# A change to a kernel

A Trainium2 kernel in Tile. Each change is traced through the code before it is run; then its result is given, and at the end why.

## The inputs

From the reference program:

~~~python
kernel_name = 'mk_adj_preln_d2_adj_64_8a1050'
~~~

The reference program's inputs, by name, type and shape:

~~~text
x: float32 [4096, 64]
adj: float32 [4096, 4096]
L0_gnn_weight: float32 [64, 64]
L0_gnn_bias: float32 [64]
L1_gnn_weight: float32 [64, 64]
L1_gnn_bias: float32 [64]
~~~

## The kernel

This version passes the check below. Parts that the changes do not touch are left out, as marked.

~~~python
import math
from contextlib import ExitStack
import numpy as np
import concourse.bass as bass
import concourse.tile as tile
from concourse import mybir
from concourse.masks import make_identity, make_lower_triangular
from concourse._compat import with_exitstack
F32 = mybir.dt.float32
BF16 = mybir.dt.bfloat16
F8 = mybir.dt.float8e4
AF = mybir.ActivationFunctionType
ALU = mybir.AluOpType
AX = mybir.AxisListType
PSUM = bass.MemoryType.PSUM
P = 128
LN_EPS = 1e-5
MIN_NORM = 1e-15
DEG_MIN = 1e-8
MAX_NEIGH = 100.0
CLIP2 = 2.0 * math.atanh(float(np.float32(1.0 - 1e-5)))
HALF_CLIP2 = float(np.float32(CLIP2 / 2.0))
CLIP2 = 2.0 * HALF_CLIP2
U_MIN = 2e-4
U_SLOPE = 2.0 * (2.0 / 3.0 - 8.0 / 15.0 * U_MIN)
Y_MIN = 2.0 ** -24
B_MIN = 1e-7
LN_SHIFT = 34
LN2 = math.log(2.0)
BIG = 128.0
W_SHIFT = 26
I32 = mybir.dt.int32
F8W = mybir.dt.float8e5
QB = 8
GRP = 16
CAND = 24
ELL = 8
EXTRA = 8
TAILW = CAND - ELL + EXTRA
SUB = 40
REST = 64
TB = 2
MAXT = 3
ROW1 = 4096.0
W8_SHIFT = 15
MAX_DEG = 30
TANH_LOW = 0.09
TANH_C = [-1 / 3, 2 / 15, -17 / 315, 62 / 2835, -1382 / 155925, 21844 / 6081075]
TANH_TOP = 20.0
# ... lines 50 to 60 left out
):
    nc = tc.nc
    N, D = x.shape
    NB = N // P
    SB = 4
    SW = SB * P
    NS = NB // SB
    DA = D + 2
    x_v = x.rearrange("(b p) c -> p b c", p=P)
    out_v = out.rearrange("(b p) c -> p b c", p=P)
    const = ctx.enter_context(tc.tile_pool(name="const", bufs=1))
    maskp = ctx.enter_context(tc.tile_pool(name="mask", bufs=1))
    vp = ctx.enter_context(tc.tile_pool(name="vp", bufs=1, space=bass.MemoryType.DRAM))
    nc.scalar.preload_act_table_set("natural_log_exp_and_others")
    ident = const.tile([P, P], F32, name="ident")
    make_identity(nc, ident)
    ones = const.tile([P, P], F32, name="ones")
    nc.vector.memset(ones, 1.0)
    shp_c = const.tile([P, 1], F32, name="shp_c")
    nc.vector.memset(shp_c, 0.5 * LN_SHIFT * LN2)
    shm_c = const.tile([P, 1], F32, name="shm_c")
    nc.vector.memset(shm_c, -0.5 * LN_SHIFT * LN2)
    low_c = const.tile([P, 1], F32, name="low_c")
    nc.vector.memset(low_c, U_SLOPE * U_MIN)
    one_deg = const.tile([P, D + 3], BF16, name="one_deg")
    nc.vector.memset(one_deg, 0.0)
    nc.vector.memset(one_deg[:, D + 2 : D + 3], 1.0)
    ident_b = const.tile([P, P], BF16, name="ident_b")
    nc.vector.tensor_copy(ident_b, ident)
    w0_sb = const.tile([D, D], F32, name="w0_sb")
    nc.scalar.dma_start(out=w0_sb, in_=w0)
    w1_sb = const.tile([D, D], F32, name="w1_sb")
    nc.scalar.dma_start(out=w1_sb, in_=w1)
    b0_sb = const.tile([P, D], F32, name="b0_sb")
    nc.scalar.dma_start(out=b0_sb, in_=b0.partition_broadcast(P))
    b1_sb = const.tile([P, D], F32, name="b1_sb")
    nc.scalar.dma_start(out=b1_sb, in_=b1.partition_broadcast(P))
    def cols(t, n=D):
        return t.unsqueeze(2).to_broadcast([t.shape[0], t.shape[1], n])
    def layernorm_relu(pool, xin, h, sq):
        mean = pool.tile([P, NB], F32, name="ln_mean")
        ve = pool.tile([P, NB], F32, name="ln_ve")
        r = pool.tile([P, NB], F32, name="ln_r")
        t = pool.tile([P, NB], F32, name="ln_t")
        nc.vector.tensor_reduce(mean, xin, AX.X, ALU.add)
        nc.vector.tensor_scalar(mean, mean, 1.0 / D, None, ALU.mult)
        nc.vector.tensor_tensor(h, xin, cols(mean), ALU.subtract)
        nc.scalar.activation(sq, h, AF.Square)
        nc.vector.tensor_reduce(ve, sq, AX.X, ALU.add)
# ... lines 110 to 115 left out
        nc.vector.tensor_tensor(r, r, t, ALU.mult)
        nc.vector.scalar_tensor_tensor(h, h, 0.0, cols(r), ALU.max, ALU.mult)
    masks = [maskp.tile([P, NB, SW], F8, name=f"mask{s}") for s in range(NS)]
    v_dram = vp.tile([N, D], F32, name="v_dram")
    with ExitStack() as l0:
        keep = l0.enter_context(tc.tile_pool(name="keep", bufs=1))
        hb = keep.tile([P, NB, DA + 1], F32, name="hb")
        lhs = keep.tile([DA, N], F32, name="lhs")
        bv = keep.tile([P, NB], F32, name="bv")
        ab = keep.tile([P, NB], F32, name="ab")
        rb = keep.tile([P, NB], F32, name="rb")
        sg = keep.tile([P, NB], F32, name="sg")
        nsg = keep.tile([P, NB], F32, name="nsg")
        kap = keep.tile([P, NB], F32, name="kap")
        with tc.tile_pool(name="prep", bufs=1) as prep, tc.tile_pool(
            name="prep_ps", bufs=2, space=PSUM
        ) as pps:
            xin = prep.tile([P, NB, D], F32, name="xin")
            nc.sync.dma_start(out=xin, in_=x_v)
            h = prep.tile([P, NB, D], F32, name="h")
            sq = prep.tile([P, NB, D], F32, name="sq")
            x2 = prep.tile([P, NB], F32, name="x2")
# ... lines 138 to 140 left out
            nc.vector.tensor_scalar(bv, x2, -1.0, 1.0, ALU.mult, ALU.add)
            nc.vector.tensor_scalar(ab, bv, -1.0, None, ALU.mult)
            nc.vector.scalar_tensor_tensor(ab, bv, B_MIN, ab, ALU.max, ALU.max)
            nc.vector.reciprocal(rb, ab)
            nc.vector.tensor_scalar(sg, bv, 0.0, 2.0, ALU.is_ge, ALU.mult)
            nc.vector.tensor_scalar(sg, sg, -1.0, None, ALU.add)
            nc.vector.tensor_scalar(nsg, sg, -HALF_CLIP2, None, ALU.mult)
            nc.vector.tensor_scalar(kap, bv, MIN_NORM, 0.5, ALU.max, ALU.mult)
            nc.vector.tensor_tensor(kap, kap, rb, ALU.mult)
            nc.vector.tensor_tensor(hb[:, :, 0:D], h, cols(rb), ALU.mult)
            nc.vector.tensor_tensor(hb[:, :, D : D + 1], x2.unsqueeze(2), rb.unsqueeze(2), ALU.mult)
            nc.vector.tensor_copy(hb[:, :, D + 1 : D + 2], rb.unsqueeze(2))
            nc.vector.memset(hb[:, :, DA : DA + 1], 0.0)
            for g in range(NS):
                tp = pps.tile([P, SW], F32, name="tp")
# ... lines 156 to 158 left out
        adjp = l0.enter_context(tc.tile_pool(name="adjp", bufs=4))
        work = l0.enter_context(tc.tile_pool(name="work", bufs=4))
        work3 = l0.enter_context(tc.tile_pool(name="work3", bufs=3))
        work2 = l0.enter_context(tc.tile_pool(name="work2", bufs=2))
        side = l0.enter_context(tc.tile_pool(name="side", bufs=2))
        fin = l0.enter_context(tc.tile_pool(name="fin", bufs=1))
        ps_u = l0.enter_context(tc.tile_pool(name="ps_u", bufs=2, space=PSUM))
        ps_a = l0.enter_context(tc.tile_pool(name="ps_a", bufs=2, space=PSUM))
        ps_g = l0.enter_context(tc.tile_pool(name="ps_g", bufs=2, space=PSUM))
        ps_m = l0.enter_context(tc.tile_pool(name="ps_m", bufs=2, space=PSUM))
        def group(s):
            hb2 = fin.tile([P, SB, DA], F32, name="hb2")
# ... lines 171 to 174 left out
            tp = ps_m.tile([P, SW], F32, name="mi")
            for k in range(SB):
                nc.tensor.transpose(tp[0:DA, bass.ts(k, P)], hb2[:, k, :], ident)
            rhs = side.tile([DA, SW], F32, name="rhs")
            nc.scalar.copy(rhs, tp[0:DA, :])
            sp = ps_m.tile([P, SW], F32, name="mi")
            for k in range(SB):
                dg = fin.tile([P, P], F32, name="dg")
# ... lines 183 to 185 left out
            sgb = side.tile([P, SW], BF16, name="sgb")
            nc.scalar.copy(sgb, sp)
            return {
                "rhs": rhs,
                "sgb": sgb,
                "g": ps_g.tile([P, SW], F32, name="g"),
            }
        def load(s, j):
            a_sb = adjp.tile([P, SB, P], F32, name="a_sb")
            nc.sync.dma_start(
                out=a_sb,
                in_=adj[bass.ts(s, SW), bass.ts(j, P)].rearrange("(b p) f -> p b f", p=P),
            )
            return a_sb
        def distance(t):
            j, gr = t["j"], t["gr"]
            u_ps = ps_u.tile([P, SW], F32, name="u_ps")
# ... lines 203 to 205 left out
            t["u"] = u = work.tile([P, SW], F32, name="u")
            t["q"] = q = work3.tile([P, SW], F32, name="q")
            t["d"] = d = work3.tile([P, SW], F32, name="d")
            t["r"] = r = work.tile([P, SW], F32, name="r")
# ... lines 210 to 216 left out
        def sum_roots(t):
            nc.gpsimd.tensor_tensor(t["u"], t["u"], t["q"], ALU.add)
        def arcsinh(t):
            nc.scalar.activation(t["u"], t["u"], AF.Ln, bias=1.0, scale=2.0)
        def clip(t):
            j, u, q = t["j"], t["u"], t["q"]
            nc.vector.tensor_scalar(
                q, t["gr"]["sgb"], nsg[:, j : j + 1], HALF_CLIP2, ALU.mult, ALU.add
            )
            nc.vector.scalar_tensor_tensor(u, u, CLIP2, q, ALU.min, ALU.max)
        def weigh_edges(t):
            nc.gpsimd.tensor_tensor(t["r"], t["u"], t["r"], ALU.mult)
            nc.gpsimd.tensor_tensor(t["r"], t["r"], t["d"], ALU.add)
        def transpose(t):
            a_ps = ps_a.tile([P, SW], BF16, name="a_ps")
            upper = t["a"].bitcast(BF16)
            for k in range(SB):
                nc.tensor.transpose(a_ps[:, bass.ts(k, P)], upper[:, k, 1 : 2 * P : 2], ident_b)
            nc.scalar.activation(masks[t["s"]][:, t["j"], :], a_ps, AF.Copy, saturate=False)
        def aggregate(t):
            s, j, r = t["s"], t["j"], t["r"]
            at = masks[s][:, j, :]
            g = t["gr"]["g"][0 : DA + 1, :]
            nc.tensor.matmul(g, lhsT=one_deg, rhs=at, start=(j == 0), stop=False)
            nc.vector.tensor_tensor(r, at, r, ALU.mult)
            nc.tensor.matmul(g, lhsT=hb[:, j, :], rhs=r, start=False, stop=(j == NB - 1))
        def finish(s, gr):
            bs = bass.ts(s, SB)
            gs = fin.tile([DA + 1, SW], F32, name="gs")
            nc.scalar.copy(gs, gr["g"][0 : DA + 1, :])
            gp = ps_m.tile([P, SW], F32, name="mi")
# ... lines 248 to 250 left out
            gc = fin.tile([P, SB, DA + 1], F32, name="gc")
            nc.vector.tensor_copy(gc, gpv)
            kd = fin.tile([P, SB], F32, name="kd")
            av = fin.tile([P, SB], F32, name="av")
            dt = fin.tile([P, SB], F32, name="dt")
            tmp = fin.tile([P, SB, D], F32, name="tmp")
# ... lines 257 to 259 left out
            nc.vector.reciprocal(kd, dt)
            nc.vector.tensor_tensor(kd, kd, kap[:, bs], ALU.mult)
            nc.vector.tensor_tensor(tmp, hb[:, bs, 0:D], gc[:, :, 0:D], ALU.mult)
            nc.vector.tensor_reduce(dt, tmp, AX.X, ALU.add)
            nc.vector.tensor_tensor(dt, dt, ab[:, bs], ALU.mult)
            nc.vector.tensor_tensor(
                av.unsqueeze(2), gc[:, :, D : D + 1], gc[:, :, D + 1 : D + 2], ALU.add
            )
            nc.vector.scalar_tensor_tensor(av, dt, -2.0, av, ALU.mult, ALU.add)
            nc.vector.tensor_tensor(av, av, ab[:, bs], ALU.mult)
            nc.vector.tensor_tensor(tmp, hb[:, bs, 0:D], cols(av), ALU.mult)
            agg = gc[:, :, 0:D]
            nc.vector.tensor_tensor(agg, agg, cols(bv[:, bs]), ALU.mult)
            nc.vector.tensor_tensor(tmp, agg, tmp, ALU.subtract)
            nc.vector.tensor_tensor(tmp, tmp, cols(kd), ALU.mult)
            tp = ps_m.tile([P, SW], F32, name="mi")
            for k in range(SB):
                nc.tensor.transpose(tp[0:D, bass.ts(k, P)], tmp[:, k, :], ident)
            at = fin.tile([DA + 1, SW], F32, name="gs")
            nc.scalar.copy(at[0:D, :], tp[0:D, :])
            tr = ps_m.tile([P, SW], F32, name="mi")
# ... lines 281 to 297 left out
        for n in range(len(tiles) + 3):
            if n < len(tiles):
                s, j = tiles[n]
                gr = group(s) if j == 0 else live[n - 1]["gr"]
                live[n] = {"s": s, "j": j, "gr": gr, "a": load(s, j)}
            with tc.manual_schedule():
# ... lines 304 to 320 left out
    l1 = ctx.enter_context(tc.tile_pool(name="l1", bufs=1))
    x1 = l1.tile([P, NB, D], F32, name="x1")
    sup = l1.tile([P, NB, 2 * D], BF16, name="sup")
    sup3 = l1.tile([P, NB, D], BF16, name="sup3")
    tri_f = l1.tile([P, P], F32, name="tri_f")
    make_lower_triangular(nc, tri_f, val=1.0, diag=False)
    nc.vector.scalar_tensor_tensor(tri_f, ident, -BIG, tri_f, ALU.mult, ALU.add)
    before = l1.tile([P, P], BF16, name="before")
    nc.vector.tensor_copy(before, tri_f)
    rest = l1.tile([P, P], BF16, name="rest")
    nc.vector.tensor_scalar(rest, tri_f, -1.0, 1.0, ALU.mult, ALU.add)
    w_c = l1.tile([P, 1], F32, name="w_c")
    nc.vector.memset(w_c, -(BIG + W_SHIFT) * LN2)
    pair = l1.tile([P, D], F32, name="pair")
    nc.vector.tensor_tensor(pair, ident[:, 0:D], ident[:, D : 2 * D], ALU.add)
    rows = l1.tile([P, NB], mybir.dt.int32, name="rows")
    nc.gpsimd.iota(rows, pattern=[[P, NB]], base=0, channel_multiplier=1)
    with tc.tile_pool(name="mid", bufs=1) as mid, tc.tile_pool(name="mid2", bufs=2) as mid2, tc.tile_pool(
        name="mid_ps", bufs=2, space=PSUM
    ) as mps:
        nc.sync.dma_start(out=x1, in_=x_v)
        h = mid.tile([P, NB, D], F32, name="h1")
        sq = mid.tile([P, NB, D], F32, name="sq1")
        vn = mid.tile([P, NB], F32, name="vn")
        th = mid.tile([P, NB], F32, name="th")
        v_all = mid.tile([P, NB, D], F32, name="v_all")
# ... lines 347 to 359 left out
        nc.vector.tensor_tensor(th, th, vn, ALU.mult)
        nc.vector.tensor_tensor(sq, v_all, cols(th), ALU.mult)
        nc.vector.tensor_tensor(x1, x1, sq, ALU.add)
        layernorm_relu(mid, x1, h, sq)
        for g in range(NS):
            bs = bass.ts(g, SB)
            tp = mps.tile([P, SW], F32, name="tp1")
            for k in range(SB):
                nc.tensor.transpose(tp[0:D, bass.ts(k, P)], h[:, g * SB + k, :], ident)
            ht = mid2.tile([D, SW], F32, name="ht")
            nc.scalar.copy(ht, tp[0:D, :])
            sp = mps.tile([P, SB, D], F32, name="sp1")
# ... lines 372 to 375 left out
            res = mid2.tile([P, SB, D], F32, name="res")
# ... lines 377 to 383 left out
    wk = ctx.enter_context(tc.tile_pool(name="wk", bufs=8))
    fk = ctx.enter_context(tc.tile_pool(name="fk", bufs=2))
    def write(s, o_ps, pool):
        bs = bass.ts(s, SB)
        ot = fk.tile([P, SW], F32, name="ot")
        nc.scalar.mul(ot, o_ps, 2.0**W_SHIFT)
        rp = pool.tile([P, SW], F32, name=f"t{s % 4}")
# ... lines 391 to 395 left out
        o_sb = fk.tile([P, SB, D], F32, name="o_sb")
        nc.vector.tensor_tensor(o_sb, rpv, x1[:, bs, :], ALU.add)
        nc.sync.dma_start(out=out_v[:, bs, :], in_=o_sb)
    for half in range(2):
        with tc.tile_pool(name=f"ps_t{half}", bufs=1, space=PSUM) as ps_t, tc.tile_pool(
            name=f"ps_o{half}", bufs=1, space=PSUM
        ) as ps_o:
            groups = range(half * 4, half * 4 + 4)
            t_ps = {s: ps_t.tile([P, SW], F32, name=f"t{s % 4}") for s in groups}
            o_ps = {s: ps_o.tile([P, SW], F32, name=f"o{s % 4}") for s in groups}
# ... lines 406 to 419 left out
            with tc.manual_schedule():
                prev = None
                for j in reversed(range(NB)):
# ... lines 423 to 434 left out
                    for s in groups:
                        ws[s] = wk.tile([P, SW], BF16, name="w")
# ... lines 437 to 462 left out
):
    nc = tc.nc
    N, D = x.shape
    NB = N // P
    NQ = NB // QB
    QR = QB * P
    DT = D + 1
    UC = 512
    NU = N // UC
    NG = N // GRP
    GB = P // GRP
    NSL = 2 * ELL + MAXT * TB
    SB = 4
    SW = SB * P
    x_v = x.rearrange("(b p) c -> p b c", p=P)
    out_v = out.rearrange("(b p) c -> p b c", p=P)
    dram = ctx.enter_context(tc.tile_pool(name="dram", bufs=1, space=bass.MemoryType.DRAM))
    tab_d = dram.tile([N, DT], F32, name="tab_d")
    hp_d = dram.tile([N, 3 * DT], BF16, name="hp_d")
    tl_d = [dram.tile([QB, P, TAILW], F32, name=f"tl_d{q}") for q in range(NQ)]
    ta_d = [dram.tile([P, SUB], F32, name=f"ta_d{q}") for q in range(NQ)]
    flag_d = dram.tile([1, 1], I32, name="flag_d")
    def by_rows(t):
        return t.rearrange("(b p) c -> p b c", p=P)
    with ExitStack() as fast:
        fast.enter_context(tc.block(name="lists", schedule_with_timeline_sim=True))
        const = fast.enter_context(tc.tile_pool(name="const", bufs=1))
        maskp = fast.enter_context(tc.tile_pool(name="mask", bufs=1))
        nc.scalar.preload_act_table_set("natural_log_exp_and_others")
        ident = const.tile([P, P], F32, name="ident")
        make_identity(nc, ident)
        ident_b = const.tile([P, P], BF16, name="ident_b")
        nc.vector.tensor_copy(ident_b, ident)
        shp_c = const.tile([P, 1], F32, name="shp_c")
        nc.vector.memset(shp_c, 0.5 * LN_SHIFT * LN2)
        shm_c = const.tile([P, 1], F32, name="shm_c")
        nc.vector.memset(shm_c, -0.5 * LN_SHIFT * LN2)
        w_c = const.tile([P, 1], F32, name="w_c")
        nc.vector.memset(w_c, (W8_SHIFT - BIG) * LN2)
        b0_sb = const.tile([P, D], F32, name="b0_sb")
        nc.scalar.dma_start(out=b0_sb, in_=b0.partition_broadcast(P))
        b1_sb = const.tile([P, D], F32, name="b1_sb")
        nc.scalar.dma_start(out=b1_sb, in_=b1.partition_broadcast(P))
        w0_sb = const.tile([D, D], F32, name="w0_sb")
        nc.scalar.dma_start(out=w0_sb, in_=w0)
        w1_sb = const.tile([D, D], F32, name="w1_sb")
        nc.scalar.dma_start(out=w1_sb, in_=w1)
        before = const.tile([P, P], BF16, name="before")
        rest = const.tile([P, P], BF16, name="rest_b")
        part_i = const.tile([P, 1], I32, name="part_i")
        nc.gpsimd.iota(part_i, pattern=[[0, 1]], base=0, channel_multiplier=1)
        grp_i = const.tile([P, 1], I32, name="grp_i")
        nc.vector.tensor_scalar(grp_i, part_i, 4, None, ALU.logical_shift_right)
        grp = const.tile([P, 1], F32, name="grp")
        nc.vector.tensor_copy(grp, grp_i)
        col8_i = const.tile([P, GB], I32, name="col8_i")
        nc.gpsimd.iota(col8_i, pattern=[[1, GB]], base=0, channel_multiplier=0)
        gm = const.tile([P, GB], F32, name="gm")
        nc.vector.tensor_scalar(gm, col8_i, grp, None, ALU.is_equal)
        pw_i = const.tile([P, 1], I32, name="pw_i")
# ... lines 523 to 525 left out
        pk = const.tile([P, GB], BF16, name="pk")
        nc.vector.tensor_scalar(pk, gm, pw_i.bitcast(F32), None, ALU.mult)
        gn = const.tile([1, 2 * NG], BF16, name="gn")
        ones_r = const.tile([1, P], BF16, name="ones_r")
        nc.vector.memset(ones_r, 1.0)
        ones_c = const.tile([P, 1], F32, name="ones_c")
        nc.vector.memset(ones_c, 1.0)
        row_b = const.tile([P, 1], F32, name="row_b")
        nc.vector.tensor_copy(row_b, part_i)
        nc.vector.tensor_scalar(row_b, row_b, ROW1, ROW1 - 1.0, ALU.mult, ALU.add)
        row128 = const.tile([P, P], F32, name="row128")
        full = const.tile([P, NQ, 6], F32, name="full")
        nc.vector.memset(full, 0.0)
        bv = const.tile([P, NB], F32, name="bv")
        kap = const.tile([P, NB], F32, name="kap")
        srb = const.tile([P, NB], F32, name="srb")
        deg = const.tile([P, NB], F32, name="deg")
        ell_v = const.tile([P, NB, ELL], F32, name="ell_v")
        ell_i = const.tile([P, NB, ELL], I32, name="ell_i")
        tail_i = const.tile([P, NB, TB], I32, name="tail_i")
        tail_r = const.tile([P, NB, TB], F32, name="tail_r")
        acc = const.tile([P, NB, D], F32, name="acc")
        nc.vector.memset(acc, 0.0)
        def cols(t, n=D):
            return t.unsqueeze(2).to_broadcast([t.shape[0], t.shape[1], n])
        def layernorm_relu(pool, xin, h, sq):
            nb = xin.shape[1]
            mean = pool.tile([P, nb], F32, name="ln_mean")
            ve = pool.tile([P, nb], F32, name="ln_ve")
            r = pool.tile([P, nb], F32, name="ln_r")
            t = pool.tile([P, nb], F32, name="ln_t")
            nc.vector.tensor_reduce(mean, xin, AX.X, ALU.add)
            nc.vector.tensor_scalar(mean, mean, 1.0 / D, None, ALU.mult)
            nc.vector.tensor_tensor(h, xin, cols(mean), ALU.subtract)
            nc.scalar.activation(sq, h, AF.Square)
            nc.vector.tensor_reduce(ve, sq, AX.X, ALU.add)
# ... lines 562 to 567 left out
            nc.vector.tensor_tensor(r, r, t, ALU.mult)
            nc.vector.scalar_tensor_tensor(h, h, 0.0, cols(r), ALU.max, ALU.mult)
        def tanh_over(pool, s):
            rn, n, th, p = (pool.tile(list(s.shape), F32, name=f"th_{k}") for k in "rntp")
# ... lines 572 to 594 left out
        masks = [maskp.tile([P, NB + 1, QR], F8, name=f"mask{q}") for q in range(NQ)]
        adjp = fast.enter_context(tc.tile_pool(name="adjp", bufs=4))
        lst = fast.enter_context(tc.tile_pool(name="lst", bufs=1))
        prep = fast.enter_context(tc.tile_pool(name="prep", bufs=1))
        late2 = masks[NQ - 2].bitcast(F32).rearrange("p b c -> p (b c)")[:, 16 * QR // 4 :]
        gn_i = late2[0:1, 0 : 2 * NG].bitcast(I32)
        nc.gpsimd.iota(gn_i, pattern=[[0, 2], [1, NG]], base=0, channel_multiplier=0)
        nc.vector.tensor_copy(gn, gn_i)
        row_i = late2[:, 2 * NG : 2 * NG + P].bitcast(I32)
        nc.gpsimd.iota(row_i, pattern=[[1, P]], base=1, channel_multiplier=0)
        nc.vector.tensor_copy(row128, row_i)
# ... lines 606 to 611 left out
        def part(at, n):
            return late[:, at : at + NB * n].rearrange("p (b c) -> p b c", c=n)
        xin = part(0, D)
        nc.sync.dma_start(out=xin, in_=x_v)
        tab = part(NB * D, DT)
        sq = part(NB * (D + DT), D)
        x2 = prep.tile([P, NB], F32, name="x2")
        ab = prep.tile([P, NB], F32, name="ab")
        sg = prep.tile([P, NB], F32, name="sg")
        h = tab[:, :, 1:DT]
        layernorm_relu(prep, xin, h, sq)
        nc.scalar.activation(sq, h, AF.Square)
        nc.vector.tensor_reduce(x2, sq, AX.X, ALU.add)
        nc.vector.tensor_scalar(bv, x2, -1.0, 1.0, ALU.mult, ALU.add)
        nc.vector.tensor_scalar(ab, bv, -1.0, None, ALU.mult)
        nc.vector.scalar_tensor_tensor(ab, bv, B_MIN, ab, ALU.max, ALU.max)
        nc.vector.reciprocal(ab, ab)
        nc.vector.tensor_scalar(kap, bv, MIN_NORM, 0.5, ALU.max, ALU.mult)
        nc.vector.tensor_tensor(kap, kap, ab, ALU.mult)
        nc.vector.tensor_scalar(sg, bv, 0.0, 2.0, ALU.is_ge, ALU.mult)
        nc.vector.scalar_tensor_tensor(srb, sg, -1.0, ab, ALU.add, ALU.mult)
        nc.vector.tensor_copy(tab[:, :, 0], srb)
        nc.sync.dma_start(out=by_rows(tab_d), in_=tab)
        hp = masks[NQ - 2].bitcast(BF16).rearrange("p b c -> p (b c)")[:, 0 : NB * 3 * DT]
        hp = hp.rearrange("p (b n c) -> p b n c", n=3, c=DT)
        for n in range(3):
            nc.vector.tensor_copy(hp[:, :, n, :], tab)
# ... lines 639 to 641 left out
        gp = fast.enter_context(tc.tile_pool(name="gp", bufs=2))
        blk = fast.enter_context(tc.tile_pool(name="blk", bufs=1))
        blk2 = fast.enter_context(tc.tile_pool(name="blk2", bufs=2))
        mid = fast.enter_context(tc.tile_pool(name="mid", bufs=1))
        ps_a = fast.enter_context(tc.tile_pool(name="ps_a", bufs=2, space=PSUM))
        ps_w = fast.enter_context(tc.tile_pool(name="ps_w", bufs=1, space=PSUM))
        ps_t = fast.enter_context(tc.tile_pool(name="ps_t", bufs=1, space=PSUM))
        ps_o = fast.enter_context(tc.tile_pool(name="ps_o", bufs=1, space=PSUM))
        ps_s = fast.enter_context(tc.tile_pool(name="ps_s", bufs=1, space=PSUM))
        ps_m = fast.enter_context(tc.tile_pool(name="ps_m", bufs=1, space=PSUM))
        EARLY = {"tail_rows":30,"differ":30,"weigh":30,"total":30,"total_tail":30,"ell_lists":30,"tail_split":20,"tail_first":20,"tail_second":20,"gather":30,"fetch":30}
        st = {}
        groups = [(0, 8), (8, 8), (16, 8), (24, 4), (28, 4)]
        def load(rb, n):
            a_ps = ps_a.tile([P, 2, SB, P], BF16, name="a_ps")
            for m in range(2):
                a_sb = adjp.tile([P, UC], F32, name="a_sb")
# ... lines 659 to 670 left out
        def pack(rb, n):
            q, b = divmod(rb, QB)
            if n == 0 and rb % 2 == 0:
                st["words"] = ps_w.tile([P, 2, NG], F32, name="words")
                nc.tensor.matmul(
                    st["words"].rearrange("p k g -> p (k g)"), lhsT=ones_r, rhs=gn,
                    start=True, stop=True,
                )
            words = st["words"]
            for j in range(2 * SB * n, 2 * SB * n + 2 * SB):
                nc.tensor.matmul(
# ... lines 682 to 688 left out
        def fetch_words(rb):
            st["wsb"] = lst.tile([P, 2, NG], F32, name="wsb")
            nc.scalar.copy(st["wsb"], st["words"])
        def search(rb):
            q, b = divmod(rb, QB)
            if b == 0:
                st["cand", q] = lst.tile([P, QB, CAND], F32, name="cand")
            src = st["wsb"][:, rb % 2, :]
            for r in range(CAND // 8):
                top = st["cand", q][:, b, r * 8 : r * 8 + 8]
                nc.vector.max(out=top, in_=src)
                if r < CAND // 8 - 1:
                    nc.vector.match_replace(
                        out=src, in_to_replace=top, in_values=src, imm_value=0.0
                    )
        def ell_lists(rb):
            q, b = divmod(rb, QB)
            w = st["cand", q][:, b : b + 2, 0:ELL]
            r2 = slice(rb, rb + 2)
            ci = lst.tile([P, 2, ELL], I32, name="ci2")
            e = lst.tile([P, 2, ELL], I32, name="e2")
            kk = lst.tile([P, 2, ELL], F32, name="kk2")
            t = lst.tile([P, 2, ELL], F32, name="t2")
            nc.vector.tensor_copy(ci, w)
            nc.vector.tensor_scalar(
                ci, ci, NG - 1, 4, ALU.bitwise_and, ALU.logical_shift_left
            )
            nc.vector.tensor_scalar(e, w.bitcast(I32), 23, None, ALU.logical_shift_right)
            nc.vector.tensor_scalar(kk, e, -134.0, None, ALU.add)
            nc.vector.tensor_tensor(t, kk, ci, ALU.add)
            nc.vector.scalar_tensor_tensor(ell_v[:, r2], kk, 0.0, t, ALU.is_gt, ALU.mult)
            nc.vector.tensor_scalar(ell_i[:, r2], ell_v[:, r2], -1.0, 0.0, ALU.add, ALU.max)
        def tail_split(q):
            cand = st["cand", q]
            fl = full[:, q, :]
            bs = bass.ts(q, QB)
            nc.vector.tensor_reduce(fl[:, 0:1], cand[:, :, CAND - 1], AX.X, ALU.max)
            nc.vector.tensor_scalar(fl[:, 0:1], fl[:, 0:1], 1.0 / NG, None, ALU.mult)
            NC = QB * CAND
            scr = mid.tile([P, 6 * NC], F32, name="scr")
            gf, e, p = (scr[:, n * NC : (n + 1) * NC].bitcast(I32) for n in range(3))
            v3 = scr[:, 3 * NC :].rearrange("p (a n b) -> p a n b", a=QB, n=3)
            w = cand.rearrange("p a b -> p (a b)")
            nc.vector.tensor_copy(gf, w)
            nc.vector.tensor_scalar(
                gf, gf, NG - 1, 4, ALU.bitwise_and, ALU.logical_shift_left
            )
            kk = e.bitcast(F32)
            t = p.bitcast(F32)
            for n in range(3):
                wi = w.bitcast(I32)
                nc.vector.tensor_scalar(p, wi, 0x7F800000, None, ALU.bitwise_and)
                nc.vector.tensor_scalar(e, wi, 23, None, ALU.logical_shift_right)
                nc.vector.tensor_tensor(w, w, p.bitcast(F32), ALU.subtract)
                nc.vector.tensor_scalar(kk, e, -134.0, None, ALU.add)
                nc.vector.tensor_tensor(t, kk, gf, ALU.add)
                nc.vector.scalar_tensor_tensor(
                    v3[:, :, n, :],
                    kk.rearrange("p (a b) -> p a b", a=QB),
                    0.0,
                    t.rearrange("p (a b) -> p a b", a=QB),
# ... lines 750 to 754 left out
            ex = lst.tile([P, QB, EXTRA], F32, name="ex")
# ... lines 756 to 760 left out
            tl = lst.tile([P, QB, TAILW], F32, name="tl")
            NL = CAND - ELL
            first = v3[:, :, 0, ELL:CAND]
            for dst, v in ((tl[:, :, 0:NL], first), (tl[:, :, NL:TAILW], ex)):
                nc.vector.tensor_scalar(dst, v, row_b, None, ALU.add)
# ... lines 766 to 772 left out
        def tail_first(q):
            ti = lst.tile([P, 8 * TAILW], F32, name="ti")
# ... lines 775 to 777 left out
            ta = lst.tile([P, SUB], F32, name="ta")
# ... lines 779 to 786 left out
            tac = lst.tile([P, 4, SUB // 4], F32, name="tac")
            nc.vector.tensor_copy(tac, ta.rearrange("p (m k) -> p k m", k=4))
            nc.sync.dma_start(out=ta_d[q], in_=tac.rearrange("p k m -> p (k m)"))
        def tail_second(q):
            M = SUB // 4
            GW = P // 8
            tb_i = lst.tile([4 * QB, GW * M], F32, name="tb_i")
# ... lines 794 to 799 left out
            tb = lst.tile([4 * QB, REST], F32, name="tb")
# ... lines 801 to 808 left out
            lt = lst.tile([32, REST], F32, name="lt")
            nc.vector.transpose(lt, tb)
            lv = lt.rearrange("p (s t n b) -> p s n b t", s=2, t=TB, n=2)
            li = lst.tile([P, QB, TB], I32, name="li")
# ... lines 813 to 820 left out
        def fetch(u):
            rb = u["ell"]
            u["hi"] = hi = blk2.tile([P, 2, D], F32, name="hi")
            nc.scalar.dma_start(out=hi, in_=by_rows(tab_d)[:, rb : rb + 2, 1:DT])
            if u["tail"]:
                t0, nt = u["tail"]
                u["hr"] = hr = blk2.tile([P, MAXT, 3 * DT], BF16, name="hr")
                nc.scalar.dma_start(out=hr[:, 0:nt, :], in_=by_rows(hp_d)[:, t0 : t0 + nt, :])
        def gather(u):
            rb = u["ell"]
            g = u["g"] = gp.tile([P, NSL, DT], F32, name="g")
            idx = [ell_i[:, rb + b, s : s + 1] for b in range(2) for s in range(ELL)]
            if u["tail"]:
                t0, nt = u["tail"]
                idx += [tail_i[:, t0 + b, t : t + 1] for b in range(nt) for t in range(TB)]
            for k, i in enumerate(idx):
# ... lines 837 to 841 left out
                )
            u["ns"] = len(idx)
        def tail_rows(u):
            if not u["tail"]:
                return
            t0, nt = u["tail"]
            nb = nt * TB
            oh = u["oh"] = blk.tile([P, MAXT * TB, P], BF16, name="oh")
            row = tail_r[:, t0 : t0 + nt].rearrange("p b t -> p (b t)")
            nc.vector.tensor_tensor(
                oh[:, 0:nb],
                row128.unsqueeze(1).to_broadcast([P, nb, P]),
                cols(row, P),
                ALU.is_equal,
            )
            mp = ps_m.tile([P, MAXT * TB, P], BF16, name="mi")
            for k in range(nb):
                nc.tensor.transpose(mp[:, k, :], oh[:, k, :], ident_b)
            mt = blk.tile([P, MAXT * TB, P], BF16, name="mt")
            nc.scalar.copy(mt[:, 0:nb], mp[:, 0:nb])
            sel = u["sel"] = ps_s.tile([P, MAXT * TB, DT], F32, name="sel")
            for k in range(nb):
                for n in range(3):
                    nc.tensor.matmul(
                        sel[:, k, :],
                        lhsT=mt[:, k, :],
                        rhs=u["hr"][:, k // TB, n * DT : n * DT + DT],
                        start=(n == 0),
                        stop=(n == 2),
                    )
        E2 = 2 * ELL
        def differ(u):
            g, rb, ns = u["g"], u["ell"], u["ns"]
            d = u["d"] = blk.tile([P, NSL, DT], F32, name="d")
            nc.vector.tensor_tensor(
                d[:, 0:E2, 0:D].rearrange("p (b s) c -> p b s c", b=2),
                g[:, 0:E2, 1:DT].rearrange("p (b s) c -> p b s c", b=2),
                u["hi"].unsqueeze(2).to_broadcast([P, 2, ELL, D]),
                ALU.subtract,
            )
            w = u["w"] = blk.tile([P, NSL], F32, name="w")
            nc.vector.tensor_tensor(
                w[:, 0:E2].rearrange("p (b s) -> p b s", b=2),
                g[:, 0:E2, 0].rearrange("p (b s) -> p b s", b=2),
                srb[:, rb : rb + 2].unsqueeze(2).to_broadcast([P, 2, ELL]),
                ALU.mult,
            )
            if ns > E2:
                sel = u["sel"][:, 0 : ns - E2]
                nc.vector.tensor_tensor(
                    d[:, E2:ns, 0:D], g[:, E2:ns, 1:DT], sel[:, :, 1:DT], ALU.subtract
                )
                nc.vector.tensor_tensor(w[:, E2:ns], g[:, E2:ns, 0], sel[:, :, 0], ALU.mult)
            rj = u["rj"] = blk.tile([P, NSL], F32, name="rj")
            gj = g[:, 0:ns, 0]
            nc.vector.scalar_tensor_tensor(rj[:, 0:ns], gj, -1.0, gj, ALU.mult, ALU.max)
            nc.scalar.activation(g[:, 0:ns, 1:DT], d[:, 0:ns, 0:D], AF.Square)
        def weigh(u, stage):
            d, ns = u["d"], u["ns"]
            if stage == 0:
                for n in ("u", "q_", "r", "dd", "s2"):
                    u[n] = blk.tile([P, NSL], F32, name=n)
            w, rj, uu, qq, r, dd, s2 = (
                u[n][:, 0:ns] for n in ("w", "rj", "u", "q_", "r", "dd", "s2")
            )
            if stage == 0:
                d2 = d[:, 0:ns, D]
                nc.vector.tensor_reduce(d2, u["g"][:, 0:ns, 1:DT], AX.X, ALU.add)
                nc.vector.tensor_tensor(w, w, d2, ALU.mult)
                nc.vector.scalar_tensor_tensor(uu, w, -1.0, w, ALU.mult, ALU.max)
                nc.vector.tensor_scalar(dd, uu, U_MIN, -U_SLOPE, ALU.min, ALU.mult)
                nc.vector.tensor_scalar(uu, uu, U_MIN, None, ALU.max)
                nc.vector.tensor_scalar(s2, w, 0.0, 2.0, ALU.is_ge, ALU.mult)
                nc.vector.scalar_tensor_tensor(qq, s2, -1.0, uu, ALU.add, ALU.add)
                nc.vector.scalar_tensor_tensor(qq, qq, Y_MIN, uu, ALU.max, ALU.mult)
                nc.scalar.activation(qq, qq, AF.Ln, scale=2.0 ** -LN_SHIFT)
                nc.scalar.activation(r, qq, AF.Exp, bias=shm_c, scale=-0.5)
                nc.scalar.activation(qq, qq, AF.Exp, bias=shp_c, scale=0.5)
                nc.vector.tensor_scalar(s2, s2, -HALF_CLIP2, CLIP2, ALU.mult, ALU.add)
            elif stage == 1:
                nc.vector.tensor_tensor(uu, uu, qq, ALU.add)
                nc.scalar.activation(uu, uu, AF.Ln, bias=1.0, scale=2.0)
            else:
                nc.vector.scalar_tensor_tensor(uu, uu, CLIP2, s2, ALU.min, ALU.max)
                nc.vector.tensor_tensor(r, uu, r, ALU.mult)
                nc.vector.scalar_tensor_tensor(r, dd, U_SLOPE * U_MIN, r, ALU.add, ALU.add)
                nc.vector.tensor_tensor(r, r, rj, ALU.mult)
        def total(u):
            d, rb, ns, r, s = u["d"], u["ell"], u["ns"], u["r"], u["g"]
            q, b = divmod(rb, QB)
            if b == 0:
                st["y", q] = blk2.tile([P, QB, DT], F32, name="y")
            if ns > E2:
                t0, nt = u["tail"]
                mr = blk.tile([P, MAXT * TB, P], F32, name="mr")
                nc.vector.tensor_tensor(
                    mr[:, 0 : nt * TB], u["oh"][:, 0 : nt * TB], cols(r[:, E2:ns], P), ALU.mult
                )
                ag = u["ag"] = ps_s.tile([P, MAXT * TB, DT], F32, name="sel")
                for k in range(nt * TB):
                    nc.tensor.matmul(
                        ag[:, k // TB, :], lhsT=mr[:, k, :], rhs=d[:, E2 + k, :],
                        start=(k % TB == 0), stop=(k % TB == TB - 1),
                    )
            re = r[:, 0:E2]
            nc.vector.scalar_tensor_tensor(
                re, ell_v[:, rb : rb + 2].rearrange("p b s -> p (b s)"), 0.0, re,
                ALU.is_gt, ALU.mult,
            )
            nc.vector.tensor_tensor(s[:, 0:E2], d[:, 0:E2], cols(re, DT), ALU.mult)
            sv = s[:, 0:E2].rearrange("p (b s) c -> p b s c", b=2)
            for n in (4, 2, 1):
                dst = sv[:, :, 0:n] if n > 1 else st["y", q][:, b : b + 2, :].unsqueeze(2)
                nc.vector.tensor_tensor(dst, sv[:, :, 0:n], sv[:, :, n : 2 * n], ALU.add)
        def total_tail(u):
            if u["tail"]:
                t0, nt = u["tail"]
                q, b = divmod(t0, QB)
                y = st["y", q][:, b : b + nt, :]
                nc.vector.tensor_tensor(y, y, u["ag"][:, 0:nt], ALU.add)
        def product(m, src, w_sb, dst):
            for g in range(src.shape[1] // SB):
                pool, name = (ps_a, "a_ps") if m else (ps_o, "o")
                tp = pool.tile([P, SW], F32, name=name)
                for k in range(SB):
                    nc.tensor.transpose(tp[0:D, bass.ts(k, P)], src[:, g * SB + k, :], ident)
                ht = mid.tile([D, SW], F32, name="ht")
                nc.scalar.copy(ht, tp[0:D, :])
                sp = pool.tile([P, SB, D], F32, name=name)
# ... lines 971 to 975 left out
        def middle(m, stage):
            b0, nb = groups[m]
            bs = slice(b0, b0 + nb)
            y = st["y", b0 // QB][:, b0 % QB : b0 % QB + nb, :]
            v = y[:, :, 0:D]
            if stage == 0:
                scr = mid.tile([P, 6 * QB * CAND], F32, name="scr")
                hq, xq = (
                    scr[:, n * nb * D : (n + 1) * nb * D].rearrange("p (b c) -> p b c", b=nb)
                    for n in range(2)
                )
                st["hq"], st["xq"] = hq, xq
                nc.sync.dma_start(out=hq, in_=by_rows(tab_d)[:, bs, 1:DT])
                nc.sync.dma_start(out=xq, in_=x_v[:, bs, :])
                kd = mid.tile([P, QB], F32, name="kd")[:, 0:nb]
                ka = mid.tile([P, QB], F32, name="ka")[:, 0:nb]
                nc.vector.tensor_scalar(kd, deg[:, bs], DEG_MIN, None, ALU.max)
                nc.vector.reciprocal(kd, kd)
                nc.vector.tensor_tensor(kd, kd, kap[:, bs], ALU.mult)
                nc.vector.tensor_tensor(ka, kd, bv[:, bs], ALU.mult)
                nc.vector.tensor_tensor(kd, kd, y[:, :, D], ALU.mult)
                nc.vector.tensor_tensor(v, v, cols(ka), ALU.mult)
                nc.vector.tensor_tensor(hq, hq, cols(kd), ALU.mult)
                nc.vector.tensor_tensor(v, v, hq, ALU.subtract)
            elif stage == 1:
                hq = st["hq"]
                def add_b0(g, sp):
                    nc.vector.tensor_tensor(
                        hq[:, bass.ts(g, SB), :],
                        sp,
                        b0_sb.unsqueeze(1).to_broadcast([P, SB, D]),
                        ALU.add,
                    )
                product(m, v, w0_sb, add_b0)
            elif stage == 2:
                hq, xq = st["hq"], st["xq"]
                vn = mid.tile([P, QB], F32, name="vn")[:, 0:nb]
                nc.scalar.activation(v, hq, AF.Square)
                nc.vector.tensor_reduce(vn, v, AX.X, ALU.add)
                th = tanh_over(mid, vn)
                nc.vector.tensor_tensor(hq, hq, cols(th), ALU.mult)
                nc.vector.tensor_tensor(xq, xq, hq, ALU.add)
                layernorm_relu(mid, xq, hq, v)
            else:
                hq, xq = st["hq"], st["xq"]
                sup = st["sup", m] = blk2.tile([P, QB, 3 * D], BF16, name="sup")
                def split(g, sp):
                    gs = bass.ts(g, SB)
                    res = v[:, gs, :]
                    nc.vector.tensor_copy(res, sp)
                    for n in range(3):
                        part = sup[:, gs, n * D : n * D + D]
                        nc.vector.tensor_copy(part, res)
                        if n < 2:
                            nc.vector.tensor_tensor(res, res, part, ALU.subtract)
                product(m, hq, w1_sb, split)
                nc.vector.tensor_tensor(
                    xq, xq, b1_sb.unsqueeze(1).to_broadcast([P, nb, D]), ALU.add
                )
                nc.vector.tensor_tensor(acc[:, bs, :], acc[:, bs, :], xq, ALU.add)
        def ranks(p, j):
            if j == NB - 1:
                st["t", p] = ps_t.tile([P, 2, SW], F32, name="t")
            t = st["t", p]
            if j < NB - 1:
                for n in range(2):
# ... lines 1042 to 1058 left out
        def collect(m, p, n):
            b0, nb = groups[m]
            pool, name = (ps_a, "a_ps") if m and n % 2 else (ps_o, "o")
            o = pool.tile([P, 2, 3 * D], F32, name=name)
            for k in range(2):
                for j in range(nb):
                    nc.tensor.matmul(
                        o[:, k, :],
                        lhsT=masks[p].bitcast(F8W)[:, b0 + j + 1, bass.ts(2 * n + k, P)],
                        rhs=st["sup", m][:, j, :],
                        start=(j == 0),
                        stop=(j == nb - 1),
                    )
            red = blk2.tile([P, 2, D], F32, name="red")
# ... lines 1073 to 1077 left out
                a, red.rearrange("p k c -> p (k c)"), 2.0**-W8_SHIFT, a, ALU.mult, ALU.add
            )
        def write(p, n):
            b = p * QB + n * SB
            nc.sync.dma_start(out=out_v[:, b : b + SB, :], in_=acc[:, b : b + SB, :])
        plan = []
        def at(when, fn, *args):
            plan.append((when, len(plan), fn, args))
        T0, TL = 6.0, 10.0
        def loaded(rb):
            return T0 + TL * (rb + 1)
        for rb in range(NB):
            for n in range(NU // 2):
                t = T0 + TL * (rb + n / 4)
                at(t, load, rb, n)
                at(t + TL / 4 * 1.3, pack, rb, n)
            if rb % 2:
                at(loaded(rb) + 1.0, fetch_words, rb)
                at(loaded(rb) + 2.0, search, rb - 1)
                at(loaded(rb) + 4.2, search, rb)
                at(loaded(rb) + 5.0, ell_lists, rb - 1)
        for q in range(NQ):
            t = loaded(q * QB + QB - 1) + 6.0
            at(t, tail_split, q)
            at(t + 12.0, tail_first, q)
            at(t + 20.0, tail_second, q)
        tails = {4: (0, 3), 5: (3, 3), 6: (6, 2)}
        for q in range(1, NQ):
            for n, (b, m) in enumerate(((0, 3), (3, 3), (6, 2))):
                tails[4 + 3 * q + n] = (q * QB + b, m)
        units = [{"ell": 2 * n, "tail": tails.get(n)} for n in range(NB // 2)]
        t = 46.0
        u_fetch = 0.0
        SH = 6.0
        ready, todo = {}, []
        for n, u in enumerate(units):
            start = max(t, loaded(u["ell"] + 1) + 6.0)
            took = 1.26 * (E2 + (u["tail"][1] * TB if u["tail"] else 0))
            t = start + took
            at(u_fetch, fetch, u)
            at(start, gather, u)
            z = start + SH
            u_fetch = z + 3.0
            at(z, tail_rows, u)
            at(z + 1.0, differ, u)
# ... lines 1123 to 1129 left out
            todo = []
            for m, (g0, nb) in enumerate(groups):
                if u["tail"] and m not in ready and g0 + nb <= sum(u["tail"]):
                    todo += [(m, z0) for z0 in (1.5, 4.5, 5.5, 7.5)]
                    ready[m] = t + 30.0
        for k, (m, z0) in enumerate(todo):
            at(z + 9.0 + z0, middle, m, k % 4)
        made = {}
        t = loaded(QB - 1) + 4.0
        for p in range(NQ):
            t = max(t, loaded(p * QB + QB - 1) + 4.0)
            for j in reversed(range(NB)):
                at(t, ranks, p, j)
# ... lines 1143 to 1163 left out
        fm = mid.tile([P, 1], F32, name="fm")
        nc.vector.tensor_reduce(fm, full, AX.XY, ALU.max)
        nc.vector.tensor_scalar(fm, fm, 1.0, None, ALU.is_ge)
        fp = ps_m.tile([P, 1], F32, name="mi")
        nc.tensor.matmul(fp[0:1, :], lhsT=fm, rhs=ones_c, start=True, stop=True)
        fi = mid.tile([1, 1], I32, name="fi")
# ... lines 1170 to 1174 left out
_INS = ["x", "adj", "L0_gnn_weight", "L0_gnn_bias", "L1_gnn_weight", "L1_gnn_bias"]
def kernel(**inputs):
# ... lines 1177 to 1180 left out
    for name in _INS:
        a = np.ascontiguousarray(inputs[name])
        arrays[f"in_{name}"] = a
        args.append(
            nc.dram_tensor(f"in_{name}", a.shape, mybir.dt.from_np(a.dtype), kind="ExternalInput").ap()
        )
    args.append(nc.dram_tensor("out_0", (4096, 64), F32, kind="ExternalOutput").ap())
# ... lines 1188 to 1192 left out
~~~

## The check

Each version is built for the chip and then run in the instruction-level simulator with its race detector on. The run must end, and the outputs must be finite and agree with the reference within bounds. A version can fail by a data race, a semaphore race, a deadlock, NaN or inf, wrong values, a read of memory that it has not written, or a refusal by the build. The simulator fills memory that was never written with NaN and refuses most reads of bytes that still belong to an earlier tile. Tile gives a tile its slot at its first write; tiles of one tag take their slots in the order in which the code first writes them, while other ready work may be reordered; a deadlock over slots is found when the kernel is built. The race detector takes semaphore waits and drains, with what follows from them, as order. Queue order serves between TensorE's matmuls and transposes, except in the row-tile case below; on another engine it does not order a compute instruction's write after an earlier compute instruction's read, whatever the distance. It also counts as data races, when nothing orders them, two engines on one PSUM bank and 32-partition quadrant, reads included; two matmuls from different row tiles of one tiling mode into one bank and quadrant; and two Pool instructions in which different Q7 cores both read or both write the same 16 partitions, the cores being counted from each operand's start partition. A wait on an engine's compute instruction covers its earlier compute instructions. Most reads of SBUF or PSUM bytes last written under another tensor's name are refused, padding included.

## Change 1, to the kernel above

~~~diff
--- before.py
+++ after.py
@@ -627,7 +627,6 @@
         nc.vector.scalar_tensor_tensor(ab, bv, B_MIN, ab, ALU.max, ALU.max)
         nc.vector.reciprocal(ab, ab)
         nc.vector.tensor_scalar(kap, bv, MIN_NORM, 0.5, ALU.max, ALU.mult)
-        nc.vector.tensor_tensor(kap, kap, ab, ALU.mult)
         nc.vector.tensor_scalar(sg, bv, 0.0, 2.0, ALU.is_ge, ALU.mult)
         nc.vector.scalar_tensor_tensor(srb, sg, -1.0, ab, ALU.add, ALU.mult)
         nc.vector.tensor_copy(tab[:, :, 0], srb)
@@ -701,14 +700,14 @@
                     nc.vector.match_replace(
                         out=src, in_to_replace=top, in_values=src, imm_value=0.0
                     )
-        def ell_lists(rb):
+        def ell_lists(rb, nb):
             q, b = divmod(rb, QB)
-            w = st["cand", q][:, b : b + 2, 0:ELL]
-            r2 = slice(rb, rb + 2)
-            ci = lst.tile([P, 2, ELL], I32, name="ci2")
-            e = lst.tile([P, 2, ELL], I32, name="e2")
-            kk = lst.tile([P, 2, ELL], F32, name="kk2")
-            t = lst.tile([P, 2, ELL], F32, name="t2")
+            w = st["cand", q][:, b : b + nb, 0:ELL]
+            r2 = slice(rb, rb + nb)
+            ci = lst.tile([P, 4, ELL], I32, name="ci4")[:, 0:nb]
+            e = lst.tile([P, 4, ELL], I32, name="e4")[:, 0:nb]
+            kk = lst.tile([P, 4, ELL], F32, name="kk4")[:, 0:nb]
+            t = lst.tile([P, 4, ELL], F32, name="t4")[:, 0:nb]
             nc.vector.tensor_copy(ci, w)
             nc.vector.tensor_scalar(
                 ci, ci, NG - 1, 4, ALU.bitwise_and, ALU.logical_shift_left
@@ -893,8 +892,8 @@
                 )
                 nc.vector.tensor_tensor(w[:, E2:ns], g[:, E2:ns, 0], sel[:, :, 0], ALU.mult)
             rj = u["rj"] = blk.tile([P, NSL], F32, name="rj")
-            gj = g[:, 0:ns, 0]
-            nc.vector.scalar_tensor_tensor(rj[:, 0:ns], gj, -1.0, gj, ALU.mult, ALU.max)
+            wn = w[:, 0:ns]
+            nc.vector.scalar_tensor_tensor(rj[:, 0:ns], wn, -1.0, wn, ALU.mult, ALU.max)
             nc.scalar.activation(g[:, 0:ns, 1:DT], d[:, 0:ns, 0:D], AF.Square)
         def weigh(u, stage):
             d, ns = u["d"], u["ns"]
@@ -907,8 +906,7 @@
             if stage == 0:
                 d2 = d[:, 0:ns, D]
                 nc.vector.tensor_reduce(d2, u["g"][:, 0:ns, 1:DT], AX.X, ALU.add)
-                nc.vector.tensor_tensor(w, w, d2, ALU.mult)
-                nc.vector.scalar_tensor_tensor(uu, w, -1.0, w, ALU.mult, ALU.max)
+                nc.vector.tensor_tensor(uu, rj, d2, ALU.mult)
                 nc.vector.tensor_scalar(dd, uu, U_MIN, -U_SLOPE, ALU.min, ALU.mult)
                 nc.vector.tensor_scalar(uu, uu, U_MIN, None, ALU.max)
                 nc.vector.tensor_scalar(s2, w, 0.0, 2.0, ALU.is_ge, ALU.mult)
@@ -927,7 +925,7 @@
                 nc.vector.scalar_tensor_tensor(r, dd, U_SLOPE * U_MIN, r, ALU.add, ALU.add)
                 nc.vector.tensor_tensor(r, r, rj, ALU.mult)
         def total(u):
-            d, rb, ns, r, s = u["d"], u["ell"], u["ns"], u["r"], u["g"]
+            d, rb, ns, r = (u[k] for k in ("d", "ell", "ns", "r"))
             q, b = divmod(rb, QB)
             if b == 0:
                 st["y", q] = blk2.tile([P, QB, DT], F32, name="y")
@@ -948,8 +946,8 @@
                 re, ell_v[:, rb : rb + 2].rearrange("p b s -> p (b s)"), 0.0, re,
                 ALU.is_gt, ALU.mult,
             )
-            nc.vector.tensor_tensor(s[:, 0:E2], d[:, 0:E2], cols(re, DT), ALU.mult)
-            sv = s[:, 0:E2].rearrange("p (b s) c -> p b s c", b=2)
+            nc.vector.tensor_tensor(d[:, 0:E2], d[:, 0:E2], cols(re, DT), ALU.mult)
+            sv = d[:, 0:E2].rearrange("p (b s) c -> p b s c", b=2)
             for n in (4, 2, 1):
                 dst = sv[:, :, 0:n] if n > 1 else st["y", q][:, b : b + 2, :].unsqueeze(2)
                 nc.vector.tensor_tensor(dst, sv[:, :, 0:n], sv[:, :, n : 2 * n], ALU.add)
@@ -1083,19 +1081,21 @@
         plan = []
         def at(when, fn, *args):
             plan.append((when, len(plan), fn, args))
-        T0, TL = 6.0, 10.0
+        T0, TL, TLOAD = 6.0, 10.0, 8.4
         def loaded(rb):
             return T0 + TL * (rb + 1)
         for rb in range(NB):
             for n in range(NU // 2):
-                t = T0 + TL * (rb + n / 4)
+                t = T0 + TLOAD * (rb + n / 4)
                 at(t, load, rb, n)
-                at(t + TL / 4 * 1.3, pack, rb, n)
+                at(t + TLOAD / 4 * 1.3, pack, rb, n)
             if rb % 2:
                 at(loaded(rb) + 1.0, fetch_words, rb)
                 at(loaded(rb) + 2.0, search, rb - 1)
                 at(loaded(rb) + 4.2, search, rb)
-                at(loaded(rb) + 5.0, ell_lists, rb - 1)
+                nl = 2 if rb < 4 else 4
+                if (rb + 1) % nl == 0:
+                    at(loaded(rb) + 5.0, ell_lists, rb + 1 - nl, nl)
         for q in range(NQ):
             t = loaded(q * QB + QB - 1) + 6.0
             at(t, tail_split, q)
~~~

### Trace

1. The diff, hunk by hunk.
- Hunk 1 removes `kap = kap * ab` in the prep section; it touches `kap` and `ab`.
- Hunk 2 gives `ell_lists` a width `nb`; the `lst` tags become `ci4`, `e4`, `kk4`, `t4`, shape [P, 4, ELL], sliced to `nb`.
- Hunk 3 forms `rj` from `w` instead of `g[:, :, 0]`.
- Hunk 4 sets `uu = rj * d2` and leaves `w` unscaled.
- Hunks 5 and 6 make `total` multiply and fold in place in `d` instead of `g`.
- Hunk 7 spaces `load` and `pack` by `TLOAD = 8.4`, keeps `loaded` on `TL = 10`, and batches `ell_lists`. It touches the order of users of `words` (`ps_w`, bufs=1), `wsb`, `cand`, `ell_i`, `ell_v`.

2. Hunks 1, 3, 4: does the arithmetic survive? With `w = srb_j * srb_i` and `|srb| = ab` after the reciprocal, the new `rj` is `|srb_j| * ab_i`. `d2` is a sum of squares, so `rj * d2` equals the old `|w * d2|`. `s2` tests `w >= 0`; the sign matches `w * d2` except where `d2` is 0, and there `d` is zero, so the edge adds nothing. The final `r * rj` gains the row's factor `ab_i`, which `kap` loses; `middle` applies `kap[:, bs]` per row. For tail slots `sel[:, :, 0]` carries the owning row's `srb`. Both writes of `w` (0:E2 and E2:ns) precede the new read of `w[:, 0:ns]`. The algebra balances.

3. Hunks 5, 6: is `d[:, 0:E2]` fully written? `differ` writes columns 0:D and `weigh` stage 0 writes column D through `d2`. The tail matmuls read `d[:, E2 + k, :]`, disjoint from 0:E2. The fold writes `sv[:, :, 0:n]` from 0:n (exact overlap) and n:2n (disjoint). `tensor_tensor` on SBUF fp32 is legal for VectorE, and Tile tracks the accesses to `d`. This holds.

4. Hunk 2 indices. Calls: rb=1 gives (0, 2), rb=3 gives (2, 2), rb=7 gives (4, 4), rb=11 gives (8, 4), rb=31 gives (28, 4). `b` is 0, 2, 4, 0, ..., 4, so `b + nb <= 8`, and rows 0 to 31 are all covered. Only the written slice of each scratch tile is read. Growth is 4 × 64 bytes per partition.

5. The lines that execute `plan` (1143 to 1163) and part of `pack` are left out. The entries are `(when, len(plan), fn, args)`, and `tail_split` is appended after all loads yet timed between them, so the printed structure only works if calls are traced in order of `when`.

6. Does `gather` still follow its `ell_lists`? New times are `loaded(rb) + 5`: rows 0-1 at 31, rows 2-3 at 51, rows 4-7 at 91, rows 8-11 at 131, rows 12-15 at 171, rows 16-19 at 211, 20-23 at 251, 24-27 at 291, 28-31 at 331. Gather starts, with `took = 20.16` without tail and 27.72 for a tail of 3:
- n=0: 46; n=1 (rows 2-3): 66.16; n=2 (rows 4-5): max(86.32, 72) = 86.32; n=3: 106.48; n=4 (rows 8-9): 126.64; n=5: 154.36; n=6 (rows 12-13): 182.08.
- n=2 at 86.32 precedes `ell_lists(4, 4)` at 91. n=4 at 126.64 precedes `ell_lists(8, 4)` at 131.
By the `at` times alone, `gather` reads `ell_i[:, 4:6]` before any write; `ell_i` has no memset. The `EARLY` table lists 30 for both `gather` and `ell_lists`, so an equal shift keeps this order. Its use is in the unseen lines. Lines 1123 to 1129 are also unseen and may not alter `t`. On the printed lines this is a read of unwritten memory as an indirect-DMA index at n=2.

7. Does `pack` still stay behind `fetch_words`? `pack(rb, 0)` for even rb replaces `st["words"]` at `6 + 8.4·rb + 2.73`. `fetch_words(rb - 1)` runs at `6 + 10·rb + 1`.
- Passing code, rb=2: pack at 6 + 20 + 3.25 = 29.25, fetch at 27; fetch first.
- New, rb=2: `pack(2, 0)` at 25.53, `fetch_words(1)` at 27. The pack comes first.
- rb=16: pack at 143.13, `fetch_words(15)` at 167. rb=30: pack at 260.73, `fetch_words(29)` at 307.
So `fetch_words(1)` copies the tile of rows 2-3, not the one of rows 0-1. Neither `pack` nor `fetch_words` is in `EARLY`.

8. What does that copy read? `pack(2, 0)` first issues `matmul(st["words"]..., lhsT=ones_r, rhs=gn, start=True, stop=True)`, which fills all 128 partitions × 2·NG = 512 fp32 columns, one whole bank. Every byte is written under the new tile, so the copy is not an unwritten read. At time 27 only `pack(2, 0)` has run (`pack(2, 1)` is at 27.63). The Trainium skill, page "PSUM — Partial Sum Buffer", states that hardware allows a synchronised read of a partial sum in the middle of an accumulation group, and here the first matmul into `words` has `start=True, stop=True`; Tile serializes the ScalarE read against the same-bank matmuls. The first `words` tile now has no reader, so its release follows its last matmul and the single slot passes on without a cycle. The result: `wsb`, `cand` and the lists for rows 0-1 hold a quarter of row block 2 and bare group numbers. The values are finite and wrong, from the first pair on.

9. Do the wrong lists index out of range? A bare group word g < 256 has exponent at most 134, so `kk <= 0` and `ell_v = 0`, `ell_i = 0`. Real words give valid column numbers. The gathers of n=0 and n=1 stay in bounds, and nothing stops the run there.

10. Late in the run: the last pack is at 6 + 8.4·31.75 + 2.73 = 275.43; `fetch_words` for rb=27, 29, 31 (287, 307, 327) all copy the final `words` tile, which stays live. No slot wait arises. `cand` (bufs=1): `ell_lists(4, 4)` at 91 precedes `tail_split(0)` at 92 and `search(8)` at 108, so it reads `cand` before `tail_split` modifies it in place. Earlier loads into `masks[NQ - 2]` start at rb=16, time 140.4, long after the prep uses of `hp` and `late2`, and Tile orders them.

11. The flag. `full` may trigger the dense path if a list overflows; that branch is in unseen lines. Partial words hold fewer neighbours, so no overflow follows from the printed code.

12. Weighing. Two faults stand. The swapped `words` of steps 7 and 8 gives wrong values, but these show only when outputs are compared at the end. The `gather` of unit 2 at 86.32 reads `ell_i[:, 4:6]` before `ell_lists(4, 4)` at 91 writes it; Tile orders by traced order, so the read is placed ahead of the write on every schedule and is met during the run. Those bytes of the `const` pool were never written, and they serve as row indices, so either the read is refused or the NaN pattern gives an out-of-bounds access. `total` likewise has only 92.32 onward, after the write, so `ell_v` is safe for that unit. The forecast is a read of unwritten memory first, with wrong values as the alternative if the unseen use of `EARLY` moves `ell_lists` ahead.

Verdict before the run: it reads memory that it has not written, or goes out of bounds (chance of passing: 4 in 100).

### Result

The version read memory that it had not written, or went out of bounds.

~~~text
RuntimeError: Attempt to read data for sbuf tensor ell_i_131 (id: 35) accessed memory that's uninitialized
~~~

## Trying a fix

Steps 6 and 7 found it: `ell_i_131` is the `ell_i` that unit 2's `gather` reads at 86.32, before `ell_lists(4, 4)` at 91. Putting `loaded` on `TLOAD` moves that write to 78.2 and also returns `fetch_words(1)` ahead of `pack(2, 0)`.

~~~diff
--- before.py
+++ after.py
@@ -1082,7 +1082,7 @@
         def at(when, fn, *args):
             plan.append((when, len(plan), fn, args))
-        T0, TL, TLOAD = 6.0, 10.0, 8.4
+        T0, TLOAD = 6.0, 8.4
         def loaded(rb):
-            return T0 + TL * (rb + 1)
+            return T0 + TLOAD * (rb + 1)
         for rb in range(NB):
             for n in range(NU // 2):
~~~

Lists for rows 4-7 and 8-11 come at 78.2 and 111.8, before gathers at 86.32 and 126.64. `fetch_words` falls at `loaded` plus 1.0, between packs at plus 0.63 and 2.73; `wsb` and `cand` keep their order. New risk: `tail_split(2)` at 213.6 shares `scr` with `middle(0)`, likely from 214.78, and `ranks` starts earlier through left-out lines. Any use of `TL` there would fail. A pass is likelier. Chance of passing: 80 in 100.

The patched version passed the check.

The run confirms that the unwritten read is gone and that the outputs agree; it was not run on a chip. The patch cures both misorders, though neither was tested alone. It gives up the separate list clock: loads no longer run ahead of it. `start` still waits only on `loaded(u["ell"] + 1) + 6.0`, 62.4 for unit 2 against the lists at 78.2, so the backlog in `t` keeps that order. The try is wrong that `ranks` starts earlier through left-out lines: `t = loaded(QB - 1) + 4.0` and the `max` in its loop are printed, and only how `t` then grows is left out.

## Why change 1 failed

The code gives the rule: the plan's times set the traced order (executor left out), so a slice's `ell_lists` must come before its `gather`. Before the change `loaded(rb) + 5.0` stood against `loaded(u["ell"] + 1) + 6.0` for the same pair. Batching moved the write for rows 4-5 from 71 to 91, past the gather at 86.32; the split of the clocks left `loaded` as it was and did not move that write. Likewise `fetch_words` must precede the next pair's first `pack`; one clock kept that.

On a chip the order would be wrong too (not run): whatever bytes lie there become row indices and may fetch wrong rows; the Trainium skill's "Debugging Trainium Hangs" gives an invalid address, followed by an abort, as the likely cause of a DMA that never completes.

The trace in hindsight. Step 6 decided the case, and its times recount and hold; step 7, which the try names beside it, found a second fault that the message does not show.

Steps 5 and 6 rested on left-out lines (the plan's executor, the use of `EARLY`, and lines 1123 to 1129, assumed not to alter `t`). The failing result settles that these do not put the write ahead of the read, and that the read is refused before an index is used. Step 8's "a quarter of row block 2" rests on unseen parts of `pack`, step 11 on the unseen flag branch, and step 12's time for `total` on unseen `at` calls.

The order in step 7 recounts, but the wrong values of steps 7 and 8 were not seen in a run: the failing version stopped first, and the patched version removes both faults at once.

To carry over. When a change batches a producer or rescales one clock of a timed `at` plan, recompute for every consumer the plan times of the call that now writes its slice and of the call that next replaces what it reads, and check that the consumer still falls between them.
